# A change to a kernel

A Trainium2 kernel in raw Bass. Each change is traced through the code before it is run; then its result is given, and at the end why.

## The inputs

From the reference program:

~~~python
kernel_name = 'mk_xattn_ffn_d1_seqx_r4_0d354f'
~~~

The reference program's inputs, by name, type and shape:

~~~text
x: float32 [4, 512, 256]
ctx_1024: float32 [4, 512, 256]
mask_Bx1x1xS2_ff0: float32 [4, 1, 1, 512]
L0_xattn_W_Q: float32 [16, 256, 64]
L0_xattn_W_K: float32 [16, 256, 64]
L0_xattn_W_V: float32 [16, 256, 64]
L0_xattn_W_O: float32 [16, 64, 256]
L0_xattn_b_Q: float32 [16, 64]
L0_xattn_b_K: float32 [16, 64]
L0_xattn_b_V: float32 [16, 64]
L0_xattn_b_O: float32 [256]
L0_ffn_shared_w1: float32 [512, 256]
L0_ffn_shared_w2: float32 [256, 512]
L0_ffn_expert_w1: float32 [8, 512, 256]
L0_ffn_expert_w2: float32 [8, 256, 512]
L0_ffn_router_w: float32 [8, 256]
L0_ffn_ln_gamma: float32 [256]
L0_ffn_ln_beta: float32 [256]
~~~

## The kernel

This version passes the check below. Parts that the changes do not touch are left out, as marked.

~~~python
from contextlib import ExitStack
import concourse.bass as bass
from concourse import mybir
F32 = mybir.dt.float32
F32R = mybir.dt.float32r
ALU = mybir.AluOpType
ACT = mybir.ActivationFunctionType
AX = mybir.AxisListType
P = 128
B, S, D = 4, 512, 256
T = B * S
NT = T // P
KT = D // P
H, DH = 16, 64
HP = H // 2
QT = S // P
# ... lines 17 to 21 left out
SCALE = float(DH) ** -0.5
W8 = 1.0 / SCALE
FAR = -1e30
S_OFF = [P * i * (i + 1) // 2 for i in range(QT)]
S_W = [P * (i + 1) for i in range(QT)]
S_ALL = P * QT * (QT + 1) // 2
T_UNITS = [[0], [1, 3], [2]]
T_W = [S - P * j for j in range(QT)]
T_OFF = {0: 0, 1: T_W[0], 3: T_W[0] + T_W[1], 2: T_W[0] + T_W[1] + T_W[3]}
# ... lines 31 to 37 stand in the diff
            return ctx.enter_context(nc.sbuf_tensor(name, shape, dt))
        def sem(name):
            return ctx.enter_context(nc.semaphore(name))
        xh, xl = sb("xh", [P, KT, T], F32R), sb("xl", [P, KT, T], F32R)
        ch, cl = sb("ch", [P, KT, T], F32R), sb("cl", [P, KT, T], F32R)
        xin = sb("xin", [P, 2, QT, D])
        cin = sb("cin", [P, 2, KT, S])
        ident = sb("ident", [P, P])
        maskb = sb("maskb", [P, S])
        seen = sb("seen", [P, P])
        ignore = sb("ignore", [P, P])
        madd = sb("madd", [P, B, S_ALL])
        stats = sb("stats", [P, QT, 6])
        mv = sb("mv", [P, QT, 2])
        var_eps = sb("var_eps", [P, QT])
        neg_half = sb("neg_half", [P, QT])
# ... lines 54 to 60 stand in the diff
        NSB = 4
        sc = sb("sc", [P, NSB, S_ALL])
        mx = sb("mx", [P, NSB, QT])
        nm = sb("nm", [P, NSB, QT])
        rs = sb("rs", [P, NSB, QT])
        rc = sb("rc", [P, NSB, QT])
        ph, pl = sb("ph", [P, 2, S_ALL], F32R), sb("pl", [P, 2, S_ALL], F32R)
        zz = sb("zz", [P, 2, S])
        sps = ctx.enter_context(nc.psum_tensor("sps", [P, 3, 512], F32))
        tps = ctx.enter_context(nc.psum_tensor("tps", [P, 2, 512], F32))
        zps = ctx.enter_context(nc.psum_tensor("zps", [P, 512], F32))
        pps = ctx.enter_context(nc.psum_tensor("pps", [P, 2, 512], F32))
        SB_ = [(0, 0), (0, P), (1, 0), (2, 0)]
# ... lines 74 to 103 stand in the diff
                    sp.wait_ge(s_xt, b - 1)
# ... lines 105 to 129 stand in the diff
            pool.wait_ge(s_gp, 3)
            pool.affine_select(out=seen[:], in_=seen[:], compare_op=ALU.is_ge, fill=0.0, base=0,
                               pattern=[[-1, P]], channel_multiplier=1).then_inc(s_gp, 1)
            pool.affine_select(out=ignore[:], in_=ignore[:], compare_op=ALU.is_ge, fill=W8 * IGNORE, base=0,
                               pattern=[[-1, P]], channel_multiplier=1).then_inc(s_gp, 1)
            for b in range(B):
                k = b % 2
                pool.wait_ge(s_ve, b + 1)
                pool.tensor_tensor(rstd[:], var_eps[:], neg_half[:], ALU.pow).then_inc(s_rstd, 1)
# ... lines 139 to 146 stand in the diff
                pool.wait_ge(s_gp, 5 + 8 * b + 4)
                for i in range(QT):
                    dg = madd[:, b, S_OFF[i] + P * i:S_OFF[i] + P * (i + 1)]
# ... lines 150 to 172 stand in the diff
                    pe.wait_ge(s_xl, b)
                for kt in range(KT):
                    for t in range(QT):
                        last = pe.transpose(pps[:, kt, t * P:(t + 1) * P], xin[:, b % 2, t, kt * P:(kt + 1) * P], ident[:])
                last.then_inc(s_xt, 1)
# ... lines 178 to 262 stand in the diff
                cols = slice(b * S, (b + 1) * S)
                act.wait_ge(s_cin[b % 2], 16 * (b // 2 + 1))
# ... lines 265 to 323 stand in the diff
                for k in range(2):
                    dve.memset(buf[DH:P, k, 0, :].bitcast(F32), 0.0).then_inc(s_zero, 1)
                    dve.memset(buf[0:DH, k, 1, :].bitcast(F32), 0.0).then_inc(s_zero, 1)
            for b in range(B):
# ... lines 328 to 334 left out
                dve.tensor_scalar(var_eps[:], mv[:, :, 1], EPS, None, ALU.add).then_inc(s_ve, 1)
                dve.wait_ge(s_rstd, b + 1)
                for t in range(QT):
                    dve.tensor_scalar(xin[:, b % 2, t, :], xin[:, b % 2, t, :], mv[:, t, 0:1], rstd[:, t:t + 1],
                                      ALU.subtract, ALU.mult).then_inc(s_xn, 1)
                dve.wait_ge(s_xh, b + 1)
# ... lines 341 to 420 stand in the diff
        ht = ctx.enter_context(nc.sbuf_tensor("ht", [P, KT, T], F32))
        gate = ctx.enter_context(nc.sbuf_tensor("gate", [P, B, QT, NE + 1], F32))
        router(nc, ap, zt, x2, ht, gate)
        expert_loop(nc, ap, x2, ht, gate, out)
def router(nc, ap, zt, x2, ht, gate):
    ctx = ExitStack()
    with ctx:
        def sb(name, shape, dt=F32):
            return ctx.enter_context(nc.sbuf_tensor(name, shape, dt))
        def sem(name):
            return ctx.enter_context(nc.semaphore(name))
        ident = sb("ident2", [P, P])
# ... lines 433 to 438 stand in the diff
        hs = sb("hs", [P, KT, S])
        stats = sb("stats2", [P, QT, 6])
        mv = sb("mv2", [P, QT, 2])
# ... lines 442 to 447 left out
        ops = ctx.enter_context(nc.psum_tensor("ops", [P, 2, 512], F32))
        hps = ctx.enter_context(nc.psum_tensor("hps", [P, 2, 512], F32))
        rps = ctx.enter_context(nc.psum_tensor("rps", [P, QT, NE], F32))
        r_in, r_gp, r_x = sem("r_in"), sem("r_gp"), sem("r_x")
# ... lines 452 to 457 stand in the diff
             r_log: 1, r_e: 1, r_ez: 1, r_res: 4, r_h: 1}
        def at(turn, s, k):
            return turn * C[s] + (C[s] + k)
# ... lines 461 to 467 stand in the diff
                sp.dma_start(xg[:], ap["x"].rearrange("(b t p) d -> b p t d", b=B, p=P)[b]).then_inc(r_x, 16)
                zv = zt.rearrange("h p (b t q) -> b t p h q", b=B, q=P)
                for t in range(QT):
                    sp.wait_ge(r_o, at(b, r_o, max(t - 1, 0)))
                    sp.dma_start(zs[:, t % 2], zv[b, t]).then_inc(r_z[t % 2], 16)
        @block.gpsimd
        def _(pool):
            for s, c in C.items():
                pool.sem_inc(s, c)
# ... lines 477 to 479 left out
            for b in range(B):
                pool.memset(gate[:, b, :, 0:1], 1.0).then_inc(r_gp, 1)
            with pool.Fori(0, B) as b:
                for k in range(2):
                    pool.wait_ge(r_ve, at(b, r_ve, k + 1))
# ... lines 485 to 494 stand in the diff
                    last.then_inc(r_o, 1)
                pe.wait_ge(r_h, at(b, r_h, 1))
                pe.wait_ge(r_hc, at(b, r_hc, 0))
                for kt in range(KT):
                    for t in range(QT):
                        last = pe.transpose(hps[:, kt, t * P:(t + 1) * P], hg[:, t, kt * P:(kt + 1) * P], ident[:])
                last.then_inc(r_ht, 1)
                pe.wait_ge(r_hc, at(b, r_hc, 1))
                pe.wait_ge(r_ez, at(b, r_ez, 0))
                for t in range(QT):
                    for kt in range(KT):
                        last = pe.matmul(rps[:, t, :], hs[:, kt, t * P:(t + 1) * P], wr[:, kt, :], start=(kt == 0), stop=(kt == 1))
                last.then_inc(r_log, 1)
        @block.scalar
        def _(act):
            with act.Fori(0, B) as b:
                act.wait_ge(r_ht, at(b, r_ht, 1))
                act.wait_ge(r_log, at(b, r_log, 0))
                act.activation(hs[:], hps[:], ACT.Copy).then_inc(r_hc, 1)
                act.wait_ge(r_hc, at(b, r_hc, 1))
                act.activation(ht[:].rearrange("p k (b n) -> p k b n", b=B)[:, :, b, :], hs[:], ACT.Copy).then_inc(r_hd, 1)
                act.wait_ge(r_e, at(b, r_e, 1))
# ... lines 517 to 524 stand in the diff
                    count[0] += 1
                    ins.then_inc(r_dve, 1)
                    dve.wait_ge(r_dve, at(b, r_dve, count[0]))
                def row(k):
                    return rows[:, k:k + 1, :].to_broadcast([P, QT, D])
                def norm(src, dst, k):
                    for t in range(QT):
                        link(dve.bn_stats(stats[:, t, :], src[:, t, :]))
                    dve.sem_inc(r_passed, 1)
                    for t in range(QT):
                        link(dve.bn_aggr(mv[:, t, :], stats[:, t, :]))
                        dve.sem_inc(r_passed, 1)
                    dve.tensor_scalar(ve[:], mv[:, :, 1], EPS, None, ALU.add).then_inc(r_ve, 1)
                    dve.wait_ge(r_pow, at(b, r_pow, k + 1))
                    for t in range(QT):
                        link(dve.tensor_scalar(dst[:, t, :], src[:, t, :], mv[:, t, 0:1], rstd[:, t:t + 1],
                                               ALU.subtract, ALU.mult))
# ... lines 542 to 553 left out
                mx, em, es, ix, pr = (tiny[:, n] for n in range(5))
# ... lines 555 to 572 left out
def expert_loop(nc, ap, x2, ht, gate, out):
    ctx = ExitStack()
    with ctx:
        def sb(name, shape, dt=F32):
            return ctx.enter_context(nc.sbuf_tensor(name, shape, dt))
        def sem(name):
            return ctx.enter_context(nc.semaphore(name))
# ... lines 580 to 588 left out
        sps = ctx.enter_context(nc.psum_tensor("sps3", [P, 2, 512], F32))
        fps = ctx.enter_context(nc.psum_tensor("fps", [P, 4, 512], F32))
        yps = ctx.enter_context(nc.psum_tensor("yps", [P, 2, 512], F32))
# ... lines 592 to 594 left out
        C = {e_w: 32, e_dve: 9, e_abs: 2, e_sum: 1, e_t: 1, e_f: 16, e_g: 16, e_y: 16, e_ym: 16, e_acc: 16}
        def at(turn, s, k):
            return turn * C[s] + (C[s] + k)
# ... lines 598 to 613 left out
        def _(pe):
            pe.wait_ge(e_one, 1)
            with pe.Fori(0, NE + 1) as e:
# ... lines 617 to 627 left out
                for c in range(B):
                    for j in range(FT):
                        pe.wait_ge(e_g, at(e, e_g, max(4 * c + j - 3, 0)))
                        for kt in range(KT):
                            last = pe.matmul(fps[:, j, :], t1[:, kt, j * P:(j + 1) * P], ht[:, kt, c * S:(c + 1) * S],
# ... lines 633 to 635 left out
                    for t in range(QT):
                        n = 4 * c + t
                        pe.wait_ge(e_ym, at(e, e_ym, max(n - 1, 0)))
                        for j in range(FT):
                            last = pe.matmul(yps[:, n % 2, 0:D], g[:, c % 2, j, t * P:(t + 1) * P], t2[:, j, :],
# ... lines 641 to 651 left out
        def _(dve):
            with dve.Fori(0, NE + 1) as e:
# ... lines 654 to 673 left out
                link(dve.scalar_tensor_tensor(out=a2[:], in0=w2[:], scalar=-1.0, in1=hb2, op0=ALU.mult, op1=ALU.is_gt))
                dve.tensor_tensor(t2[:], t2[:], a2[:], ALU.subtract).then_inc(e_t, 1)
                for n in range(NT):
# ... lines 677 to 680 left out
                    dve.scalar_tensor_tensor(out=y[:, n % 2, :], in0=yps[:, n % 2, 0:D], scalar=gate[:, c, t, bass.ds(e, 1)],
                                             in1=s2b[:], op0=ALU.mult, op1=ALU.mult).then_inc(e_ym, 1)
                    dve.wait_ge(e_ym, at(e, e_ym, n + 1))
                    dve.tensor_tensor(x2[:, c, t, :], x2[:, c, t, :], y[:, n % 2, :], ALU.add).then_inc(e_acc, 1)
def kernel(**inputs):
    import numpy as _np
    import concourse.bacc as _bacc
    from concourse import mybir as _mybir
    from concourse.bass_utils import run_bass_kernel_spmd as _run
    a = {k: _np.asarray(v) for k, v in inputs.items()}
# ... lines 691 to 704 stand in the diff
        "w1": c(_np.concatenate([a[ffn + "shared_w1"][None], a[ffn + "expert_w1"]]).reshape(NE + 1, F, KT, P).transpose(0, 3, 2, 1)),
        "w2": c(_np.concatenate([a[ffn + "shared_w2"][None], a[ffn + "expert_w2"]]).reshape(NE + 1, D, FT, P).transpose(0, 3, 2, 1)),
        "wr": c(a[ffn + "router_w"].reshape(NE, KT, P).transpose(2, 1, 0)),
    }
    nc = _bacc.Bacc("TRN2", target_bir_lowering=False, num_devices=1)
# ... lines 710 to 716 stand in the diff
~~~

## The check

Each version is built for the chip and then run in the instruction-level simulator with its race detector on. The run must end, and the outputs must be finite and agree with the reference within bounds. A version can fail by a data race, a semaphore race, a deadlock, NaN or inf, wrong values, a read of memory that it has not written, or a refusal by the build. The simulator fills memory that was never written with NaN and refuses most reads of bytes that still belong to an earlier tile.

## Change 1, to the kernel above

~~~diff
--- before.py
+++ after.py
@@ -31,7 +31,7 @@
 def wait_alone(eng, s, value, passed):
     eng.wait_ge(s, value)
     eng.sem_inc(passed, 1)
-def attention(nc, x, ctx_t, mask, wkqv, bqkv, ident_d, zt):
+def attention(nc, x, ctx_t, mask, wkqv, bkq_d, ident_d, zt):
     ctx = ExitStack()
     with ctx:
         def sb(name, shape, dt=F32):
@@ -54,7 +54,8 @@
         rstd = sb("rstd", [P, QT])
         wraw = sb("wraw", [P, 3, KT, P])
         wh, wl = sb("wh", [P, 3, KT, P], F32R), sb("wl", [P, 3, KT, P], F32R)
-        bias = sb("bias", [P, 2, 4])
+        bias = sb("bias", [P, HP, 2])
+        bkq = sb("bkq", [P, 2])
         kh, kl = sb("kh", [P, 2, S], F32R), sb("kl", [P, 2, S], F32R)
         qh, ql = sb("qh", [P, 2, 2, S], F32R), sb("ql", [P, 2, 2, S], F32R)
         vv = sb("vv", [P, 2, QT, 2, 2 * DH], F32R)
@@ -74,30 +75,55 @@
         s_const = sem("s_const")
         s_xin = [sem(f"s_xin{k}") for k in range(2)]
         s_cin = [sem(f"s_cin{k}") for k in range(2)]
-        s_w, s_bias = sem("s_w"), [sem("s_bias0"), sem("s_bias1")]
-        s_zero = sem("s_zero")
-        s_gp = sem("s_gp")
+        s_zero, s_gp, s_tab, passed = sem("s_zero"), sem("s_gp"), sem("s_tab"), sem("passed")
         s_bn, s_agg, s_ve, s_rstd, s_xn = (sem(n) for n in ("s_bn", "s_agg", "s_ve", "s_rstd", "s_xn"))
         s_xt, s_xh, s_xl, s_chi, s_clo = (sem(n) for n in ("s_xt", "s_xh", "s_xl", "s_chi", "s_clo"))
-        s_tab = sem("s_tab")
-        s_wh, s_wl = sem("s_wh"), sem("s_wl")
+        s_wkq, s_wv, s_skq, s_sv = (sem(n) for n in ("s_wkq", "s_wv", "s_skq", "s_sv"))
         s_proj, s_hi, s_lo = sem("s_proj"), sem("s_hi"), sem("s_lo")
         s_sc, s_dg, s_max, s_nm, s_exp, s_rc, s_nrm = (sem(n) for n in ("s_sc", "s_dg", "s_max", "s_nm", "s_exp", "s_rc", "s_nrm"))
         s_t, s_ph, s_pl, s_z, s_zc, s_za = (sem(n) for n in ("s_t", "s_ph", "s_pl", "s_z", "s_zc", "s_za"))
         s_zo = [sem("s_zo0"), sem("s_zo1")]
-        passed = sem("passed")
         NH = 2 * B
-        C = {s_w: 16, s_bias[0]: 16, s_wh: 1, s_wl: 1,
-             s_proj: 3 * B, s_hi: 4 * B, s_lo: 4 * B, s_sc: 3 * NH, s_dg: 2 * NH, s_max: 4 * NH, s_nm: NH,
-             s_exp: 4 * NH, s_rc: NH, s_nrm: 4 * NH, s_t: 3 * NH, s_ph: 3 * NH, s_pl: 3 * NH,
-             s_z: NH, s_zc: NH, s_za: NH, s_zo[0]: 16 * B // 2, s_zo[1]: 16 * B // 2}
+        C = {s_wkq: 16, s_wv: 16, s_skq: 3, s_sv: 2, s_proj: 3 * B, s_hi: 4 * B, s_lo: 4 * B,
+             s_sc: 3 * NH, s_dg: 2 * NH, s_max: 4 * NH, s_nm: NH, s_exp: 4 * NH, s_rc: NH, s_nrm: 4 * NH,
+             s_t: 3 * NH, s_ph: 3 * NH, s_pl: 3 * NH, s_z: NH, s_zc: NH, s_za: NH,
+             s_zo[0]: 16 * B // 2, s_zo[1]: 16 * B // 2}
         def at(turn, s, k):
             return turn * C[s] + (C[s] + k)
-        steps = range(-4, NH)
+        K_, Q_, V_ = 0, 1, 2
+        def unit(which, u):
+            return 3 * (u - 1) if which == V_ else 3 * (u - 3) + 1 + which
+        def split(index, last=False):
+            if last and index > unit(V_, 2):
+                return split(unit(V_, 2)) + (index >= unit(V_, 3))
+            return 4 * (index // 3) + (1, 2, 4)[index % 3] + (index < unit(V_, -1))
+        def projected(index, last=False):
+            if last and index > unit(V_, 2):
+                return projected(unit(V_, 2)) + (index >= unit(V_, 3))
+            return index + 1 + (index < unit(V_, -1))
+        START = dict(C)
+        START[s_proj] += unit(K_, 0) + 1
+        START[s_hi] += 4 * (unit(K_, 0) // 3) + 1 + 1
+        START[s_lo] = START[s_hi]
+        def step_projections(k, last):
+            which = (K_, Q_) if k % 2 else (V_,)
+            u = (k + 5) // 2 if k % 2 else (k + 2) // 2
+            return [(w, u) for w in which if 0 <= u < (B if last else B + 3)]
+        def schedule(eng, step):
+            for k in range(-5, 0):
+                step(0, k, False)
+            with eng.Fori(0, HP - 1) as hp:
+                for k in range(NH):
+                    step(hp, k, False)
+            for k in range(NH):
+                step(HP - 1, k, True)
+        def head(n, last):
+            return 0 <= n < (NH if last else NH + 3)
         block = ctx.enter_context(nc.Block())
         @block.sync
         def _(sp):
             sp.dma_start(ident[:], ident_d).then_inc(s_const, 16)
+            sp.dma_start(bias[:], bkq_d).then_inc(s_const, 16)
             for b in range(B):
                 k = b % 2
                 if b >= 2:
@@ -105,25 +131,32 @@
                     sp.wait_ge(s_clo, b - 1)
                 sp.dma_start(xin[:, k], x[b * S:(b + 1) * S, :].rearrange("(t p) d -> p t d", p=P)).then_inc(s_xin[k], 16)
                 sp.dma_start(cin[:, k], ctx_t[:, :, b * S:(b + 1) * S]).then_inc(s_cin[k], 16)
+                if b == 0:
+                    sp.dma_start(wraw[:, 0:2], wkqv[0, :, 0:2]).then_inc(s_wkq, 16)
+                    sp.dma_start(wraw[:, 2], wkqv[0, :, 2]).then_inc(s_wv, 16)
             for b in range(B):
                 if b:
                     sp.wait_ge(s_tab, b)
                 sp.dma_start(maskb[:], mask[b]).then_inc(s_const, 16)
-                sp.wait_ge(s_const, 16 * (b + 2))
-            with sp.Fori(0, HP) as hp:
-                sp.wait_ge(s_wl, at(hp, s_wl, 0))
-                sp.dma_start(wraw[:], wkqv[hp]).then_inc(s_w, 16)
-                sp.wait_ge(s_za, at(hp, s_za, 0))
-                sp.dma_start(bias[:, 0], bqkv[hp]).then_inc(s_bias[0], 16)
+                sp.wait_ge(s_const, 16 * (b + 3))
+            def turn(hp, last):
+                if not last:
+                    sp.wait_ge(s_skq, at(hp, s_skq, C[s_skq]))
+                    sp.dma_start(wraw[:, 0:2], wkqv[hp + 1, :, 0:2]).then_inc(s_wkq, 16)
+                    sp.wait_ge(s_sv, at(hp, s_sv, C[s_sv]))
+                    sp.dma_start(wraw[:, 2], wkqv[hp + 1, :, 2]).then_inc(s_wv, 16)
                 for u in range(B):
                     sp.wait_ge(s_za, at(hp, s_za, 2 * u + 2))
                     sp.dma_start(zt[hp, :, u * S:(u + 1) * S], zz[:, u % 2]).then_inc(s_zo[u % 2], 16)
+            with sp.Fori(0, HP - 1) as hp:
+                turn(hp, False)
+            turn(HP - 1, True)
             for k in range(2):
                 sp.wait_ge(s_zo[k], C[s_zo[k]] * (HP + 1))
         @block.gpsimd
         def _(pool):
-            for s, c in C.items():
-                pool.sem_inc(s, c)
+            for s in C:
+                pool.sem_inc(s, START[s])
             pool.memset(seen[:], 1.0).then_inc(s_gp, 1)
             pool.memset(ignore[:], 0.0).then_inc(s_gp, 1)
             pool.memset(neg_half[:], -0.5).then_inc(s_gp, 1)
@@ -139,8 +172,26 @@
                 pool.wait_ge(s_chi, b + 1)
                 pool.tensor_tensor(cl[:, :, b * S:(b + 1) * S], cin[:, k], ch[:, :, b * S:(b + 1) * S].bitcast(F32),
                                    ALU.subtract).then_inc(s_clo, 1)
+            def split_kq(turn, version):
+                wait_alone(pool, s_wkq, at(turn, s_wkq, 16 * (version + 1)), passed)
+                if version:
+                    wait_alone(pool, s_lo, at(turn, s_lo, split(unit(Q_, B - 1))), passed)
+                pool.tensor_copy(bkq[:], bias[:, turn + version, 0:2]).then_inc(s_skq, 1)
+                pool.tensor_copy(wh[:, 0:2], wraw[:, 0:2]).then_inc(s_skq, 1)
+                pool.wait_ge(s_skq, at(turn, s_skq, C[s_skq] * version + 2))
+                pool.tensor_tensor(wl[:, 0:2], wraw[:, 0:2], wh[:, 0:2].bitcast(F32), ALU.subtract).then_inc(s_skq, 1)
+            def split_v(turn, version):
+                wait_alone(pool, s_wv, at(turn, s_wv, 16 * (version + 1)), passed)
+                if version:
+                    wait_alone(pool, s_proj, at(turn, s_proj, projected(unit(V_, B - 1))), passed)
+                pool.tensor_copy(wh[:, 2], wraw[:, 2]).then_inc(s_sv, 1)
+                pool.wait_ge(s_sv, at(turn, s_sv, C[s_sv] * version + 1))
+                pool.tensor_tensor(wl[:, 2], wraw[:, 2], wh[:, 2].bitcast(F32), ALU.subtract).then_inc(s_sv, 1)
+            pool.wait_ge(s_const, 32)
+            split_kq(0, 0)
+            split_v(0, 0)
             for b in range(B):
-                pool.wait_ge(s_const, 16 * (b + 2))
+                pool.wait_ge(s_const, 16 * (b + 3))
                 for i in range(QT):
                     pool.tensor_scalar(madd[:, b, S_OFF[i]:S_OFF[i] + S_W[i]], maskb[:, 0:S_W[i]], W8, None,
                                        ALU.mult).then_inc(s_gp, 1)
@@ -150,23 +201,12 @@
                     pool.tensor_tensor(dg, dg, ignore[:], ALU.add).then_inc(s_gp, 1)
                 pool.wait_ge(s_gp, 5 + 8 * b + 8)
                 pool.sem_inc(s_tab, 1)
-            with pool.Fori(0, HP) as hp:
-                def nrm(n):
-                    wait_alone(pool, s_rc, at(hp, s_rc, n + 1), passed)
-                    for i in range(QT):
-                        e = sc[:, n % NSB, S_OFF[i]:S_OFF[i] + S_W[i]]
-                        pool.tensor_scalar(e, e, rc[:, n % NSB, i:i + 1], None, ALU.mult).then_inc(s_nrm, 1)
-                pool.wait_ge(s_w, at(hp, s_w, 16))
-                wait_alone(pool, s_proj, at(hp, s_proj, 0), passed)
-                pool.tensor_copy(wh[:], wraw[:]).then_inc(s_wh, 1)
-                pool.wait_ge(s_wh, at(hp, s_wh, 1))
-                pool.tensor_tensor(wl[:], wraw[:], wh[:].bitcast(F32), ALU.subtract).then_inc(s_wl, 1)
-                for k in steps:
-                    if 0 <= k + 1 < NH:
-                        nrm(k + 1)
+            with pool.Fori(0, HP - 1) as hp:
+                split_kq(hp, 1)
+                split_v(hp, 1)
         @block.tensor
         def _(pe):
-            pe.wait_ge(s_const, 16)
+            pe.wait_ge(s_const, 32)
             for b in range(B):
                 pe.wait_ge(s_xn, 4 * (b + 1))
                 if b:
@@ -178,85 +218,80 @@
             pe.wait_ge(s_xl, B)
             pe.wait_ge(s_clo, B)
             pe.wait_ge(s_zero, 8)
-            with pe.Fori(0, HP) as hp:
-                def project(u, which):
-                    n = 3 * u + which
-                    before = n - 2
-                    done = {0: 1, 1: 3, 2: 4}
-                    if before >= 0:
-                        pe.wait_ge(s_lo, at(hp, s_lo, 4 * (before // 3) + done[before % 3]))
-                    else:
-                        pe.wait_ge(s_lo, at(hp, s_lo, 0))
-                    dst = pps[:, n % 2, :]
-                    cols = slice(u * S, (u + 1) * S)
-                    if which < 2:
-                        a, al = (ch, cl) if which == 0 else (xh, xl)
-                        g = 0
-                        for kt in range(KT):
-                            for w_, a_ in ((wh, a), (wh, al), (wl, a)):
-                                last = pe.matmul(dst, w_[:, which, kt, :], a_[:, kt, cols], start=(g == 0), stop=(g == 5))
-                                g += 1
-                    else:
-                        for t in range(QT):
-                            g = 0
-                            tc_ = slice(u * S + t * P, u * S + (t + 1) * P)
-                            for kt in range(KT):
-                                for w_, a_ in ((wh, ch), (wl, ch), (wh, cl)):
-                                    last = pe.matmul(dst[:, t * P:(t + 1) * P], a_[:, kt, tc_], w_[:, 2, kt, :],
-                                                     start=(g == 0), stop=(g == 5))
-                                    g += 1
-                    last.then_inc(s_proj, 1)
-                def scores(n):
-                    u, s = n // 2, n % 2
-                    pe.wait_ge(s_lo, at(hp, s_lo, 4 * u + 3))
-                    for i in range(QT):
-                        bank, col = SB_[i]
-                        if i != 1:
-                            left = 4 * (n - 1) + (2, 2, 3, 4)[i]
-                            pe.wait_ge(s_max, at(hp, s_max, max(left, 0)))
-                        dst = sps[:, bank, col:col + S_W[i]]
-                        qs = slice(i * P, (i + 1) * P)
-                        for g, (a, k_) in enumerate(((qh, kh), (qh, kl), (ql, kh))):
-                            last = pe.matmul(dst, a[:, u % 2, s, qs], k_[:, u % 2, 0:S_W[i]], start=(g == 0), stop=(g == 2))
-                        if i != 0:
-                            last.then_inc(s_sc, 1)
-                def turn_probs(n):
-                    pe.wait_ge(s_nrm, at(hp, s_nrm, 4 * n + 4))
-                    for m, unit in enumerate(T_UNITS):
-                        g = 3 * n + m
-                        pe.wait_ge(s_pl, at(hp, s_pl, max(g - 1, 0)))
-                        col = 0
-                        for j in unit:
-                            for i in range(j, QT):
-                                last = pe.transpose(tps[:, g % 2, col:col + P],
-                                                    sc[:, n % NSB, S_OFF[i] + j * P:S_OFF[i] + (j + 1) * P], ident[:])
-                                col += P
-                        last.then_inc(s_t, 1)
-                def values(n):
-                    u, s = n // 2, n % 2
-                    pe.wait_ge(s_za, at(hp, s_za, max(n, 0)))
-                    if s == 0:
-                        pe.wait_ge(s_lo, at(hp, s_lo, 4 * u + 4))
-                    pe.wait_ge(s_pl, at(hp, s_pl, 3 * n + 3))
-                    for g, (j, p_) in enumerate((j, p_) for j in range(QT) for p_ in (ph, pl)):
-                        last = pe.matmul(zps[:, j * P:S], vv[:, u % 2, j, s, :], p_[:, n % 2, T_OFF[j]:T_OFF[j] + T_W[j]],
-                                         start=(g == 0), stop=(g == 7))
-                    last.then_inc(s_z, 1)
-                pe.wait_ge(s_wl, at(hp, s_wl, 1))
-                for k in steps:
-                    if k >= 0:
-                        turn_probs(k)
-                    if 0 <= k + 2 < NH:
-                        scores(k + 2)
-                    if k >= 0:
-                        values(k)
-                    u, odd = (k + 4) // 2, (k + 4) % 2
-                    if u < B:
-                        if odd:
-                            project(u, 2)
-                        else:
-                            project(u, 0)
-                            project(u, 1)
+            def project(turn, which, u, last_turn):
+                n = unit(which, u)
+                if which == K_ and u in (0, B):
+                    pe.wait_ge(s_skq, at(turn, s_skq, C[s_skq] * (u // B + 1)))
+                if which == V_ and u in (0, B):
+                    pe.wait_ge(s_sv, at(turn, s_sv, C[s_sv] * (u // B + 1)))
+                if n >= unit(K_, 1):
+                    pe.wait_ge(s_lo, at(turn, s_lo, split(n - 2, last_turn)))
+                dst = pps[:, n % 2, :]
+                u %= B
+                if which == V_:
+                    for t in range(QT):
+                        tokens = slice(u * S + t * P, u * S + (t + 1) * P)
+                        terms = [(a_[:, kt, tokens], w_[:, V_, kt, :]) for kt in range(KT)
+                                 for a_, w_ in ((ch, wh), (ch, wl), (cl, wh))]
+                        for g, (a_, w_) in enumerate(terms):
+                            last = pe.matmul(dst[:, t * P:(t + 1) * P], a_, w_, start=(g == 0), stop=(g == len(terms) - 1))
+                else:
+                    high_in, low_in = (ch, cl) if which == K_ else (xh, xl)
+                    tokens = slice(u * S, (u + 1) * S)
+                    terms = [(w_[:, which, kt, :], a_[:, kt, tokens]) for kt in range(KT)
+                             for w_, a_ in ((wh, high_in), (wh, low_in), (wl, high_in))]
+                    for g, (w_, a_) in enumerate(terms):
+                        last = pe.matmul(dst, w_, a_, start=(g == 0), stop=(g == len(terms) - 1))
+                last.then_inc(s_proj, 1)
+            def scores(turn, n):
+                u, s = n // 2, n % 2
+                if s == 0:
+                    pe.wait_ge(s_lo, at(turn, s_lo, split(unit(Q_, u))))
+                for i in range(QT):
+                    bank, col = SB_[i]
+                    if i != 1:
+                        pe.wait_ge(s_max, at(turn, s_max, 4 * (n - 1) + (2, 2, 3, 4)[i]))
+                    dst = sps[:, bank, col:col + S_W[i]]
+                    queries = slice(i * P, (i + 1) * P)
+                    terms = ((qh, kh), (qh, kl), (ql, kh))
+                    for g, (q_, k_) in enumerate(terms):
+                        last = pe.matmul(dst, q_[:, u % 2, s, queries], k_[:, u % 2, 0:S_W[i]],
+                                         start=(g == 0), stop=(g == len(terms) - 1))
+                    if i != 0:
+                        last.then_inc(s_sc, 1)
+            def turn_probs(turn, n):
+                pe.wait_ge(s_nrm, at(turn, s_nrm, 4 * n + 4))
+                for m, tiles in enumerate(T_UNITS):
+                    g = 3 * n + m
+                    pe.wait_ge(s_pl, at(turn, s_pl, g - 1))
+                    col = 0
+                    for j in tiles:
+                        for i in range(j, QT):
+                            last = pe.transpose(tps[:, g % 2, col:col + P],
+                                                sc[:, n % NSB, S_OFF[i] + j * P:S_OFF[i] + (j + 1) * P], ident[:])
+                            col += P
+                    last.then_inc(s_t, 1)
+            def values(turn, n, last_turn):
+                u, s = n // 2, n % 2
+                pe.wait_ge(s_za, at(turn, s_za, n))
+                if s == 0:
+                    pe.wait_ge(s_lo, at(turn, s_lo, split(unit(V_, u), last_turn)))
+                pe.wait_ge(s_pl, at(turn, s_pl, 3 * n + 3))
+                terms = [(j, p_) for j in range(QT) for p_ in (ph, pl)]
+                for g, (j, p_) in enumerate(terms):
+                    last = pe.matmul(zps[:, j * P:S], vv[:, u % 2, j, s, :], p_[:, n % 2, T_OFF[j]:T_OFF[j] + T_W[j]],
+                                     start=(g == 0), stop=(g == len(terms) - 1))
+                last.then_inc(s_z, 1)
+            def step(turn, k, last_turn):
+                if k >= 0:
+                    turn_probs(turn, k)
+                for which, u in step_projections(k, last_turn):
+                    project(turn, which, u, last_turn)
+                if k >= 0:
+                    values(turn, k, last_turn)
+                if head(k + 3, last_turn):
+                    scores(turn, k + 3)
+            schedule(pe, step)
         @block.scalar
         def _(act):
             for b in range(B):
@@ -265,59 +300,52 @@
                 act.activation(ch[:, :, cols], cin[:, b % 2], ACT.Copy).then_inc(s_chi, 1)
                 act.wait_ge(s_xt, b + 1)
                 act.activation(xh[:, :, cols], pps[:, :, :], ACT.Copy).then_inc(s_xh, 1)
-            with act.Fori(0, HP) as hp:
-                def high(u, which):
-                    n = 3 * u + which
-                    act.wait_ge(s_proj, at(hp, s_proj, n + 1))
-                    src = pps[:, n % 2, :]
-                    if which == 0:
-                        act.wait_ge(s_sc, at(hp, s_sc, max(3 * (2 * u - 2), 0)))
-                        act.activation(kh[:, u % 2, :], src, ACT.Identity, bias=bias[:, 0, 1:2]).then_inc(s_hi, 1)
-                    elif which == 1:
-                        for s in range(2):
-                            rows = slice(s * DH, (s + 1) * DH)
-                            act.activation(qh[rows, u % 2, s, :], src[rows, :], ACT.Identity,
-                                           bias=bias[rows, 0, 0:1]).then_inc(s_hi, 1)
-                    else:
-                        act.wait_ge(s_z, at(hp, s_z, max(2 * u - 2, 0)))
-                        act.activation(vv[:, u % 2, :, :, 0:DH], src.rearrange("p (t s d) -> p t s d", t=QT, s=2),
-                                       ACT.Copy).then_inc(s_hi, 1)
-                def exps(n):
-                    act.wait_ge(s_nm, at(hp, s_nm, n + 1))
-                    for i in range(QT):
-                        e = sc[:, n % NSB, S_OFF[i]:S_OFF[i] + S_W[i]]
-                        act.activation(e, e, ACT.Exp, bias=nm[:, n % NSB, i:i + 1], scale=SCALE,
-                                       accum_out=rs[:, n % NSB, i:i + 1]).then_inc(s_exp, 1)
-                def probs_high(n):
-                    act.wait_ge(s_z, at(hp, s_z, max(n - 1, 0)))
-                    for m, unit in enumerate(T_UNITS):
-                        g = 3 * n + m
-                        act.wait_ge(s_t, at(hp, s_t, g + 1))
-                        w = sum(T_W[j] for j in unit)
-                        o = T_OFF[unit[0]]
-                        act.activation(ph[:, n % 2, o:o + w], tps[:, g % 2, 0:w], ACT.Copy).then_inc(s_ph, 1)
-                def z_copy(n):
-                    u, s = n // 2, n % 2
-                    rows = slice(s * DH, (s + 1) * DH)
-                    act.wait_ge(s_z, at(hp, s_z, n + 1))
-                    if s == 0:
-                        act.wait_ge(s_zo[u % 2], at(hp, s_zo[u % 2], max(16 * (u // 2), 0)))
-                    act.activation(zz[rows, u % 2, :], zps[0:DH, :], ACT.Identity, bias=bias[rows, 0, 2:3]).then_inc(s_zc, 1)
-                act.wait_ge(s_bias[0], at(hp, s_bias[0], 16))
-                for k in steps:
-                    if k >= 0:
-                        probs_high(k)
-                    if 0 <= k + 2 < NH:
-                        exps(k + 2)
-                    if k >= 0:
-                        z_copy(k)
-                    u, odd = (k + 4) // 2, (k + 4) % 2
-                    if u < B:
-                        if odd:
-                            high(u, 2)
-                        else:
-                            high(u, 0)
-                            high(u, 1)
+            def high(turn, which, u, last_turn):
+                n = unit(which, u)
+                act.wait_ge(s_proj, at(turn, s_proj, projected(n, last_turn)))
+                src = pps[:, n % 2, :]
+                if which == K_:
+                    act.wait_ge(s_sc, at(turn, s_sc, 3 * (2 * u - 2)))
+                    act.activation(kh[:, u % 2, :], src, ACT.Identity, bias=bkq[:, K_:K_ + 1]).then_inc(s_hi, 1)
+                elif which == Q_:
+                    for s in range(2):
+                        rows = slice(s * DH, (s + 1) * DH)
+                        act.activation(qh[rows, u % 2, s, :], src[rows, :], ACT.Identity,
+                                       bias=bkq[rows, Q_:Q_ + 1]).then_inc(s_hi, 1)
+                else:
+                    act.wait_ge(s_z, at(turn, s_z, 2 * u - 2))
+                    act.activation(vv[:, u % 2, :, :, 0:DH], src.rearrange("p (t s d) -> p t s d", t=QT, s=2),
+                                   ACT.Copy).then_inc(s_hi, 1)
+            def exps(turn, n):
+                act.wait_ge(s_nm, at(turn, s_nm, n + 1))
+                for i in range(QT):
+                    e = sc[:, n % NSB, S_OFF[i]:S_OFF[i] + S_W[i]]
+                    act.activation(e, e, ACT.Exp, bias=nm[:, n % NSB, i:i + 1], scale=SCALE,
+                                   accum_out=rs[:, n % NSB, i:i + 1]).then_inc(s_exp, 1)
+            def probs_high(turn, n):
+                act.wait_ge(s_z, at(turn, s_z, n - 1))
+                for m, tiles in enumerate(T_UNITS):
+                    g = 3 * n + m
+                    act.wait_ge(s_t, at(turn, s_t, g + 1))
+                    w, o = sum(T_W[j] for j in tiles), T_OFF[tiles[0]]
+                    act.activation(ph[:, n % 2, o:o + w], tps[:, g % 2, 0:w], ACT.Copy).then_inc(s_ph, 1)
+            def z_copy(turn, n):
+                u, s = n // 2, n % 2
+                rows = slice(s * DH, (s + 1) * DH)
+                act.wait_ge(s_z, at(turn, s_z, n + 1))
+                if s == 0:
+                    act.wait_ge(s_zo[u % 2], at(turn, s_zo[u % 2], 16 * (u // 2)))
+                act.activation(zz[rows, u % 2, :], zps[0:DH, :], ACT.Copy).then_inc(s_zc, 1)
+            def step(turn, k, last_turn):
+                if k >= 0:
+                    probs_high(turn, k)
+                if head(k + 1, last_turn):
+                    exps(turn, k + 1)
+                for which, u in step_projections(k, last_turn):
+                    high(turn, which, u, last_turn)
+                if k >= 0:
+                    z_copy(turn, k)
+            schedule(act, step)
         @block.vector
         def _(dve):
             for buf in (qh, ql):
@@ -341,80 +369,76 @@
                 cols = slice(b * S, (b + 1) * S)
                 dve.tensor_tensor(xl[:, :, cols], pps[:, :, :], xh[:, :, cols].bitcast(F32), ALU.subtract).then_inc(s_xl, 1)
             dve.wait_ge(s_tab, B)
-            with dve.Fori(0, HP) as hp:
-                def low(u, which):
-                    n = 3 * u + which
-                    src = pps[:, n % 2, :]
-                    if which == 0:
-                        dve.wait_ge(s_hi, at(hp, s_hi, 4 * u + 1))
-                        dve.scalar_tensor_tensor(out=kl[:, u % 2, :], in0=src, scalar=bias[:, 0, 1:2],
-                                                 in1=kh[:, u % 2, :].bitcast(F32), op0=ALU.add, op1=ALU.subtract).then_inc(s_lo, 1)
-                    elif which == 1:
-                        dve.wait_ge(s_hi, at(hp, s_hi, 4 * u + 3))
-                        for s in range(2):
-                            rows = slice(s * DH, (s + 1) * DH)
-                            dve.scalar_tensor_tensor(out=ql[rows, u % 2, s, :], in0=src[rows, :], scalar=bias[rows, 0, 0:1],
-                                                     in1=qh[rows, u % 2, s, :].bitcast(F32), op0=ALU.add,
-                                                     op1=ALU.subtract).then_inc(s_lo, 1)
-                    else:
-                        dve.wait_ge(s_hi, at(hp, s_hi, 4 * u + 4))
-                        dve.tensor_tensor(vv[:, u % 2, :, :, DH:2 * DH], src.rearrange("p (t s d) -> p t s d", t=QT, s=2),
-                                          vv[:, u % 2, :, :, 0:DH].bitcast(F32), ALU.subtract).then_inc(s_lo, 1)
-                def masked_max(n):
-                    u = n // 2
-                    dve.wait_ge(s_t, at(hp, s_t, max(3 * (n - NSB + 1), 0)))
-                    dve.wait_ge(s_sc, at(hp, s_sc, 3 * n + 1))
-                    dg = sps[:, 0, 0:2 * 256].rearrange("p (a c) -> p a c", a=2)[:, :, 0:P]
-                    sb2 = seen[:].rearrange("p (a c) -> p a c", a=1).to_broadcast([P, 2, P])
-                    dve.tensor_tensor(dg, dg, sb2, ALU.mult).then_inc(s_dg, 1)
-                    wait_alone(dve, s_dg, at(hp, s_dg, 2 * n + 1), passed)
-                    for i in range(QT):
-                        if i == 2:
-                            dve.wait_ge(s_sc, at(hp, s_sc, 3 * n + 3))
-                            dg = sps[:, 1:3, :].rearrange("p a c -> p (a c)")[:, 256:256 + 640 + P]
-                            dg = bass.AP(dg.tensor, dg.offset, [list(dg.ap[0]), [640, 2], [1, P]])
-                            dve.tensor_tensor(dg, dg, sb2, ALU.mult).then_inc(s_dg, 1)
-                            wait_alone(dve, s_dg, at(hp, s_dg, 2 * n + 2), passed)
-                        bank, col = SB_[i]
-                        dve.tensor_tensor_reduce(out=sc[:, n % NSB, S_OFF[i]:S_OFF[i] + S_W[i]],
-                                                 in0=sps[:, bank, col:col + S_W[i]],
-                                                 in1=madd[:, u, S_OFF[i]:S_OFF[i] + S_W[i]],
-                                                 scale=1.0, scalar=-3.0e38, op0=ALU.add, op1=ALU.max,
-                                                 accum_out=mx[:, n % NSB, i:i + 1]).then_inc(s_max, 1)
-                    dve.wait_ge(s_max, at(hp, s_max, 4 * n + 4))
-                    dve.tensor_scalar(nm[:, n % NSB, :], mx[:, n % NSB, :], -SCALE, None, ALU.mult).then_inc(s_nm, 1)
-                def recip(n):
-                    dve.wait_ge(s_exp, at(hp, s_exp, 4 * n + 4))
-                    dve.reciprocal(rc[:, n % NSB, :], rs[:, n % NSB, :]).then_inc(s_rc, 1)
-                def probs_low(n):
-                    for m, unit in enumerate(T_UNITS):
-                        g = 3 * n + m
-                        dve.wait_ge(s_ph, at(hp, s_ph, g + 1))
-                        w = sum(T_W[j] for j in unit)
-                        o = T_OFF[unit[0]]
-                        dve.tensor_tensor(pl[:, n % 2, o:o + w], tps[:, g % 2, 0:w], ph[:, n % 2, o:o + w].bitcast(F32),
-                                          ALU.subtract).then_inc(s_pl, 1)
-                def z_add(n):
-                    u, s = n // 2, n % 2
-                    rows = slice(s * DH, (s + 1) * DH)
-                    dve.wait_ge(s_zc, at(hp, s_zc, n + 1))
-                    dve.tensor_tensor(zz[rows, u % 2, :], zps[DH:P, :], zz[rows, u % 2, :], ALU.add).then_inc(s_za, 1)
-                for k in steps:
-                    if 0 <= k + 1 < NH:
-                        recip(k + 1)
-                    if k >= 0:
-                        probs_low(k)
-                    if 0 <= k + 2 < NH:
-                        masked_max(k + 2)
-                    if k >= 0:
-                        z_add(k)
-                    u, odd = (k + 4) // 2, (k + 4) % 2
-                    if u < B:
-                        if odd:
-                            low(u, 2)
-                        else:
-                            low(u, 0)
-                            low(u, 1)
+            seen2 = seen[:].rearrange("p (a c) -> p a c", a=1).to_broadcast([P, 2, P])
+            def low(turn, which, u, last_turn):
+                n = unit(which, u)
+                src = pps[:, n % 2, :]
+                dve.wait_ge(s_hi, at(turn, s_hi, split(n, last_turn)))
+                if which == K_:
+                    dve.scalar_tensor_tensor(out=kl[:, u % 2, :], in0=src, scalar=bkq[:, K_:K_ + 1],
+                                             in1=kh[:, u % 2, :].bitcast(F32), op0=ALU.add, op1=ALU.subtract).then_inc(s_lo, 1)
+                elif which == Q_:
+                    for s in range(2):
+                        rows = slice(s * DH, (s + 1) * DH)
+                        dve.scalar_tensor_tensor(out=ql[rows, u % 2, s, :], in0=src[rows, :], scalar=bkq[rows, Q_:Q_ + 1],
+                                                 in1=qh[rows, u % 2, s, :].bitcast(F32), op0=ALU.add,
+                                                 op1=ALU.subtract).then_inc(s_lo, 1)
+                else:
+                    dve.tensor_tensor(vv[:, u % 2, :, :, DH:2 * DH], src.rearrange("p (t s d) -> p t s d", t=QT, s=2),
+                                      vv[:, u % 2, :, :, 0:DH].bitcast(F32), ALU.subtract).then_inc(s_lo, 1)
+            def masked_max(turn, n):
+                u = (n // 2) % B
+                dve.wait_ge(s_t, at(turn, s_t, 3 * (n - NSB + 1)))
+                dve.wait_ge(s_sc, at(turn, s_sc, 3 * n + 1))
+                dg = sps[:, 0, 0:2 * 256].rearrange("p (a c) -> p a c", a=2)[:, :, 0:P]
+                dve.tensor_tensor(dg, dg, seen2, ALU.mult).then_inc(s_dg, 1)
+                wait_alone(dve, s_dg, at(turn, s_dg, 2 * n + 1), passed)
+                for i in range(QT):
+                    if i == 2:
+                        dve.wait_ge(s_sc, at(turn, s_sc, 3 * n + 3))
+                        dg = sps[:, 1:3, :].rearrange("p a c -> p (a c)")[:, 256:256 + 640 + P]
+                        dg = bass.AP(dg.tensor, dg.offset, [list(dg.ap[0]), [640, 2], [1, P]])
+                        dve.tensor_tensor(dg, dg, seen2, ALU.mult).then_inc(s_dg, 1)
+                        wait_alone(dve, s_dg, at(turn, s_dg, 2 * n + 2), passed)
+                    bank, col = SB_[i]
+                    dve.tensor_tensor_reduce(out=sc[:, n % NSB, S_OFF[i]:S_OFF[i] + S_W[i]],
+                                             in0=sps[:, bank, col:col + S_W[i]],
+                                             in1=madd[:, u, S_OFF[i]:S_OFF[i] + S_W[i]],
+                                             scale=1.0, scalar=-3.0e38, op0=ALU.add, op1=ALU.max,
+                                             accum_out=mx[:, n % NSB, i:i + 1]).then_inc(s_max, 1)
+                dve.wait_ge(s_max, at(turn, s_max, 4 * n + 4))
+                dve.tensor_scalar(nm[:, n % NSB, :], mx[:, n % NSB, :], -SCALE, None, ALU.mult).then_inc(s_nm, 1)
+            def normalise(turn, n):
+                dve.wait_ge(s_exp, at(turn, s_exp, 4 * n + 4))
+                dve.reciprocal(rc[:, n % NSB, :], rs[:, n % NSB, :]).then_inc(s_rc, 1)
+                dve.wait_ge(s_rc, at(turn, s_rc, n + 1))
+                for i in range(QT):
+                    e = sc[:, n % NSB, S_OFF[i]:S_OFF[i] + S_W[i]]
+                    dve.tensor_scalar(e, e, rc[:, n % NSB, i:i + 1], None, ALU.mult).then_inc(s_nrm, 1)
+            def probs_low(turn, n):
+                for m, tiles in enumerate(T_UNITS):
+                    g = 3 * n + m
+                    dve.wait_ge(s_ph, at(turn, s_ph, g + 1))
+                    w, o = sum(T_W[j] for j in tiles), T_OFF[tiles[0]]
+                    dve.tensor_tensor(pl[:, n % 2, o:o + w], tps[:, g % 2, 0:w], ph[:, n % 2, o:o + w].bitcast(F32),
+                                      ALU.subtract).then_inc(s_pl, 1)
+            def z_add(turn, n):
+                u, s = n // 2, n % 2
+                rows = slice(s * DH, (s + 1) * DH)
+                dve.wait_ge(s_zc, at(turn, s_zc, n + 1))
+                dve.tensor_tensor(zz[rows, u % 2, :], zps[DH:P, :], zz[rows, u % 2, :], ALU.add).then_inc(s_za, 1)
+            def step(turn, k, last_turn):
+                if k >= 0:
+                    probs_low(turn, k)
+                if head(k + 2, last_turn):
+                    masked_max(turn, k + 2)
+                if head(k + 1, last_turn):
+                    normalise(turn, k + 1)
+                for which, u in step_projections(k, last_turn):
+                    low(turn, which, u, last_turn)
+                if k >= 0:
+                    z_add(turn, k)
+            schedule(dve, step)
 def experts(nc, ap, zt, out):
     with ExitStack() as ctx:
         x2 = ctx.enter_context(nc.sbuf_tensor("x2", [P, B, QT, D], F32))
@@ -433,6 +457,8 @@
         wo = sb("wo", [P, HP, D])
         rows = sb("rows", [P, 3, D])
         wr = sb("wr", [P, KT, NE])
+        bv = sb("bv", [P, HP])
+        bvw = sb("bvw", [P, HP, P])
         zs = sb("zs", [P, 2, HP, P])
         xg = sb("xg", [P, QT, D])
         hg = sb("hg", [P, QT, D])
@@ -452,6 +478,7 @@
         r_z = [sem("r_z0"), sem("r_z1")]
         r_o, r_dve, r_ve, r_pow, r_ht, r_hc, r_hd, r_log, r_e, r_ez = (sem(n) for n in (
             "r_o", "r_dve", "r_ve", "r_pow", "r_ht", "r_hc", "r_hd", "r_log", "r_e", "r_ez"))
+        r_bv, r_bo = sem("r_bv"), sem("r_bo")
         r_res, r_h, r_passed = sem("r_res"), sem("r_h"), sem("r_passed")
         NLINK = 38
         C = {r_x: 16, r_z[0]: 32, r_z[1]: 32, r_o: 4, r_dve: NLINK, r_ve: 2, r_pow: 2, r_ht: 1, r_hc: 1, r_hd: 1,
@@ -461,7 +488,7 @@
         block = ctx.enter_context(nc.Block())
         @block.sync
         def _(sp):
-            for d, s in ((ident, "ident"), (wo, "wo"), (rows, "rows"), (wr, "wr")):
+            for d, s in ((ident, "ident"), (wo, "wo"), (rows, "rows"), (wr, "wr"), (bv, "bv")):
                 sp.dma_start(d[:], ap[s]).then_inc(r_in, 16)
             with sp.Fori(0, B) as b:
                 sp.wait_ge(r_h, at(b, r_h, 0))
@@ -485,10 +512,16 @@
                     pool.tensor_tensor(rstd[:], ve[:], neg_half[:], ALU.pow).then_inc(r_pow, 1)
         @block.tensor
         def _(pe):
-            pe.wait_ge(r_in, 64)
+            pe.wait_ge(r_in, 80)
+            pe.wait_ge(r_bv, 1)
+            for h in range(HP):
+                last = pe.matmul(ops[:, 1, 0:D], bvw[:, h, :], wo[:, h, :], start=(h == 0), stop=(h == HP - 1))
+            last.then_inc(r_bo, 1)
             with pe.Fori(0, B) as b:
                 for t in range(QT):
                     pe.wait_ge(r_z[t % 2], at(b, r_z[t % 2], 16 * (t // 2 + 1)))
+                    if t == 1:
+                        pe.wait_ge(r_bv, 2)
                     pe.wait_ge(r_res, at(b, r_res, max(t - 1, 0)))
                     for h in range(HP):
                         last = pe.matmul(ops[:, t % 2, 0:D], zs[:, t % 2, h, :], wo[:, h, :], start=(h == 0), stop=(h == HP - 1))
@@ -517,8 +550,12 @@
                 act.activation(small[:, 1], small[:, 0], ACT.Exp).then_inc(r_ez, 1)
         @block.vector
         def _(dve):
-            dve.wait_ge(r_in, 64)
+            dve.wait_ge(r_in, 80)
             dve.wait_ge(r_gp, 1 + NE + B)
+            dve.tensor_copy(bvw[:], bv[:].rearrange("p (h o) -> p h o", o=1).to_broadcast([P, HP, P])).then_inc(r_bv, 1)
+            dve.wait_ge(r_bo, 1)
+            dve.tensor_tensor(rows[:, 0, :], rows[:, 0, :], ops[:, 1, 0:D], ALU.add).then_inc(r_bv, 1)
+            dve.wait_ge(r_bv, 2)
             with dve.Fori(0, B) as b:
                 count = [0]
                 def link(ins):
@@ -691,14 +728,15 @@
     c = _np.ascontiguousarray
     wkqv = _np.stack([a[f"L0_xattn_W_{n}"] for n in "KQV"])
     wkqv = wkqv.reshape(3, HP, 2, KT, P, DH).transpose(1, 4, 0, 3, 2, 5)
-    bqkv = _np.stack([a[f"L0_xattn_b_{n}"] for n in "QKVV"]).reshape(4, HP, P).transpose(1, 2, 0)
+    bkq = _np.stack([a[f"L0_xattn_b_{n}"] for n in "KQ"]).reshape(2, HP, P).transpose(2, 1, 0)
     ffn = "L0_ffn_"
     arrays = {
         "x": c(a["x"].reshape(T, D)),
         "ctx_t": c(a["ctx_1024"].reshape(T, KT, P).transpose(2, 1, 0)),
         "mask": c(_np.broadcast_to(a["mask_Bx1x1xS2_ff0"].reshape(B, 1, S), (B, P, S))),
         "wkqv": c(wkqv.reshape(HP, P, 3, KT, P)),
-        "bqkv": c(bqkv),
+        "bkq": c(bkq),
+        "bv": c(a["L0_xattn_b_V"].reshape(HP, P).T),
         "ident": _np.eye(P, dtype=_np.float32),
         "wo": c(a["L0_xattn_W_O"].reshape(HP, P, D).transpose(1, 0, 2)),
         "rows": c(_np.broadcast_to(_np.stack([a["L0_xattn_b_O"], a[ffn + "ln_gamma"], a[ffn + "ln_beta"]]), (P, 3, D))),
@@ -710,7 +748,7 @@
     ap = {n: nc.dram_tensor(f"in_{n}", v.shape, _mybir.dt.from_np(v.dtype), kind="ExternalInput").ap() for n, v in arrays.items()}
     out = nc.dram_tensor("out", (T, D), _mybir.dt.float32, kind="ExternalOutput").ap()
     zt = nc.dram_tensor("zt", (HP, P, T), _mybir.dt.float32, kind="Internal").ap()
-    attention(nc, ap["x"], ap["ctx_t"], ap["mask"], ap["wkqv"], ap["bqkv"], ap["ident"], zt)
+    attention(nc, ap["x"], ap["ctx_t"], ap["mask"], ap["wkqv"], ap["bkq"], ap["ident"], zt)
     experts(nc, ap, zt, out)
     r = _run(nc, [{f"in_{n}": v for n, v in arrays.items()}], core_ids=[0])
     return _np.asarray(r.results[0]["out"]).reshape(B, S, D)
~~~

### Trace

1. The diff, in order.
- Signature and tiles: `bqkv` becomes `bkq_d`, `bias` is [P, HP, 2], and `bkq` [P, 2] is new.
- Semaphores: s_w, s_bias, s_wh and s_wl go; s_wkq, s_wv, s_skq and s_sv come. START, unit, split, projected, schedule and head are new.
- SP: the bias DMA is on s_const, weights are prefetched one turn ahead, and the last turn is peeled.
- Pool: split_kq and split_v are new; the normalising moves to DVE.
- PE, ACT, DVE: a rolling pipeline over head pairs, with scores(k+3), exps(k+1) and masked_max(k+2).
- z_copy loses its bias.
- Router: bv, bvw, r_bv and r_bo; a product in ops bank 1 is added to rows[:, 0].
- Host: bkq and bv arrays.

2. Indices. K u=0..6 gives -8,-5,-2,1,4,7,10; Q is one more; V u=0..4 gives -3,0,3,6,9. `step_projections` gives k=-5: K0,Q0; -3: K1,Q1; -2: V0; -1: K2,Q2; 0: V1; 1: K3,Q3; 2: V2; 3: K4,Q4; 4: V3; 5: K5,Q5; 6: V4; 7: K6,Q6. So the order is -8,-7,-5,-4,-3,...,11, with -6 missing. A middle turn runs 0..11, 12 units, matching C[s_proj]=12. V1 of the next turn follows index 11.

3. Does START match? s_proj starts at C-7. K0 brings it to -6, and `projected(-8)` = -8+1+1 = -6. Q0 is -5, K1 is -4, and `projected(-5)` = -4. s_hi and s_lo start at C-12+2 = C-10. After K0 they are -9, and split(-8) = -12+2+1 = -9. After Q0: -7 and split(-7) = -7. K1 -6, Q1 -4, V0 -3, K2 -2, Q2 0 all equal split. The counts agree.

4. Last turn. The units are 0,1,2,3,6. projected(6) = 4+1 = 5, the fifth. split(6) = 5+1 = 6, and the increments are 1+1+2+1+1 = 6. V3 waits for split(4, last) = 5. Bank 0 was last used by index 2, finished at 4, so the bank is free.

5. pps reuse. n=-5 in bank 1 waits for -7 (Q0, same bank). n=-4 in bank 0 waits for split(-6) = -7, which covers K0. n=0 in a later turn waits for at(-2) = 14 of the previous turn, and split(10) = 14. n=-8 and -7 have no s_lo wait; is a transposed x still being read there? `pe.wait_ge(s_xl, B)` closes that. `low` waits for split(n) in s_hi, hence after both Q halves, so ACT and DVE do not meet in one bank.

6. Weights. s_wkq starts at 16 and the first DMA adds 16. That DMA is not ordered with Pool's `pool.sem_inc(s, START[s])`. Can a wait pass early? The only reader waits for at(0, 16) = 32, which needs both, and Pool's increment precedes its wait. Version 1 at turn 0 waits for 48, and the second DMA is issued after s_skq reaches 6 = 3+3, when the wl pass has read wraw. PE for K4 waits for 3+6 = 9: START 3, first split 3, second split 3. s_sv gives 2+2+2 = 6 likewise.

7. Overwrite of wh and bkq. split_kq version 1 waits for s_lo split(2) = 4, that is V1, K3 and both Q3 subtractions. These follow ACT's reads of bkq and PE's reads of wh through s_hi and s_proj. split_v waits for projected(6) = 7, V3's matmuls. The index `turn + version` is at most 6+1 = 7, below HP. wkqv[hp + 1] likewise.

8. s_const now counts ident, bias and masks, and SP does not wait for s_const between ident, bias and mask 0. Can mask 0 stand in for bias at a wait for 32? SP at b=2 waits for s_xt≥1, and PE raises s_xt only after `pe.wait_ge(s_const, 32)`. Mask 0 is issued later, so 32 means ident and bias. Mask waits are 16*(b+3): 48 to 96, correct.

9. Attention buffers. masked_max(n) waits for s_t 3*(n-3), so head n-4's transposes are done and the four slots of sc, nm, rs and rc are free. kh and qh at u wait for s_sc 3*(2u-2), the scores of u-2. vv waits for s_z 2u-2. ph waits for s_z n-1, tps for s_pl g-1, and zps for s_za n. Negative targets at turn 0 lie below START. All parities carry over: 8 heads, 12 units, 24 transpose groups and 4 sequences are even. `(n // 2) % B` returns head 8 to mask 0.

10. Cycles? At step k PE's turn_probs(k) needs normalise(k), DVE step k-1. masked_max(k+2) needs scores(k+2), PE step k-1. exps(k+1) needs nm(k+1), DVE step k-1. normalise(k+1) needs exps(k+1), which ACT reaches after probs_high(k), fed by PE's transposes. The projection waits reach back two units. high K needs scores up to k+2, issued at step k-1. values(k) needs z_add(k-1). scores(k+3) needs maxima of k+2, which DVE does before its low. Each points backward. The prologue: k=-3 scores(0); k=-2 scores(1), masked_max(0); k=-1 scores(2), masked_max(1), exps(0), normalise(0). The loop starts at scores(3), masked_max(2), exps(1): continuous. Last-turn heads stop at 7.

11. DVE reads rc straight after the reciprocal. The Trainium skill says same-engine read after write of a [P,1] scalar can be stale; `dve.wait_ge(s_rc, at(turn, s_rc, n + 1))` stands between them.

12. SP turn: zz at u is stored after s_za 2u+2; z_copy waits for s_zo 16*(u//2), with C=32 per parity. The final wait 32*9 equals START 32 plus 8*32. SP's turn 1 weight waits (s_skq 9, s_sv 6) are met during turn 0, so no cycle.

13. V bias. The normalised weights sum to 1, so b_V passes through to z and becomes b_V·W_O. `bvw[:, h, :]` repeats bv[p, h] over 128 columns; its product with wo[:, h, :] gives each output row that sum. bv is reshape(HP, P).T, the layout of wo. It is added to rows 0, b_O. z_copy without a bias then gives the same result, up to rounding.

14. Router order. PE waits for r_bv 1, writes ops bank 1, and DVE adds after r_bo. PE's first write to bank 1 in the loop comes behind `pe.wait_ge(r_bv, 2)`; t=0 uses bank 0. r_in is 5*16 = 80. DVE waits for r_bv 2 before reading rows. The add has one PSUM and one SBUF input, which is legal. Other readers of `rows` stand in omitted lines; the printed `row(k)` is DVE's.

15. Operands and space. bkq host shape is (P, HP, 2) with K first, matching K_=0. Attention grows by about 40 bytes from roughly 189 KiB, under 208; bvw adds 4 KiB in the much smaller router. Pool touches SBUF only, and each core reads its own partitions.

16. Weighing: no fault was found. The riskiest access is Pool's rewrite of bkq and wh[:, 0:2] one turn ahead, closed by `wait_alone(pool, s_lo, at(turn, s_lo, split(unit(Q_, B - 1))), passed)`. What remains is the unordered initial increment of s_wkq and s_wv beside the first DMAs, where only the full sum is awaited. The forecast is a pass.

Verdict before the run: it passes the check (chance of passing: 82 in 100).

### Result

The version passed the check.

## Why change 1 passed

A near version failed with a data race:

~~~text
PsumBankConflict: PSUM bank conflict (core 0): Activation READ(pps) and the earlier PE WRITE(pps) both use PSUM bank 7, partitions 0-31, and nothing orders them: the earlier instruction is PE instruction #69 and engine Activation is only synchronized with PE instructions through #50.
Prior Instruction I-397 :  PE Matmult wait:S[s_sv]>=4 out=[dt.float32@pps_set+512:[[1024, 128], [1, 128]]] in=[dt.float32r@wh_set+512:[[768, 128], [1, 128]], dt.float32r@ch_set:[[4096, 128], [1, 128]]] start_tensor_calc=True stop_tensor_calc=False tile_size=(128, 128) tile_position=(0, 0) 
[cut]
~~~

From that version to this one (the hunks that bear on the fault; 7 others are left out):

~~~diff
--- before.py
+++ after.py
@@ -94,7 +94,11 @@
         def unit(which, u):
             return 3 * (u - 1) if which == V_ else 3 * (u - 3) + 1 + which
-        def split(index):
+        def split(index, last=False):
+            if last and index > unit(V_, 2):
+                return split(unit(V_, 2)) + (index >= unit(V_, 3))
             return 4 * (index // 3) + (1, 2, 4)[index % 3] + (index < unit(V_, -1))
-        def projected(index):
+        def projected(index, last=False):
+            if last and index > unit(V_, 2):
+                return projected(unit(V_, 2)) + (index >= unit(V_, 3))
             return index + 1 + (index < unit(V_, -1))
         START = dict(C)
@@ -221,6 +225,6 @@
                 if which == V_ and u in (0, B):
                     pe.wait_ge(s_sv, at(turn, s_sv, C[s_sv] * (u // B + 1)))
-                if u:
-                    pe.wait_ge(s_lo, at(turn, s_lo, split(n - 2)))
+                if n >= unit(K_, 1):
+                    pe.wait_ge(s_lo, at(turn, s_lo, split(n - 2, last_turn)))
                 dst = pps[:, n % 2, :]
                 u %= B
~~~

The easiest place to break is reuse of the two `pps` banks in the prologue. V0 has u=0 and n=-3, so it writes bank 1 of `pps`, which K1 (n=-5) used one step earlier. In the near version `if u:` skips the `s_lo` wait for V0 as well as for K0 and Q0. The printed matmul carries `wait:S[s_sv]>=4` (2 at the start plus 2), writes `pps_set+512`, and conflicts with an Activation read in PSUM bank 7, the second `pps` bank. That read is likely `high` for K1; the message does not name it.

Here `if n >= unit(K_, 1):` tests -3 >= -5, so V0 waits for split(-5) = -6. That count includes K1's subtraction, which itself follows K1's ACT read. K0 and Q0 alone skip; their banks were freed by `pe.wait_ge(s_xl, B)`.

That two engines may not touch one bank and quadrant unordered comes from the message and from the skill page on PSUM.

The last turn was also corrected. Without `last`, V3 on PE would wait for split(4) = 6, while V1, K3, Q3 and V2 supply 1+1+2+1 = 5. The near version would likely hang there (not run). The added `last` makes the target 5.

The trace in hindsight. The forecast was right. Step 5 decided it, with the counts of steps 3 and 4. Step 5 works n=-5, -4 and a later n=0 but leaves out n=-3, the one projection the near version left unguarded; its wait is split(-5) = -6, after K1. Step 4 does close the last-turn counts: targets 5 and 6 match the increments. Step 16 names the rewrite of `wh` and `bkq` as riskiest, while the near run broke in `pps`. Step 14 rests partly on left-out readers of `rows`. The pass settles, for the simulator, the open doubt about Pool's first increment beside the weight DMAs, and the unseen readers; it settles nothing about a chip.

To carry over. When a loop is turned into a rolling pipeline with a prologue and a peeled last turn, check for every prologue unit which earlier unit used its PSUM bank and whether its wait is really issued, then recount the targets for units the last turn skips.
